# Patch embedding, iterated pseudo-inverse attention and a top-two expert mixture

A Trainium2 kernel in raw Bass, and a series of changes to it. Each change is traced through the code, then its result is given.

The kernel takes 64 series in 8 blocks of 8, cuts each into 45 patches, and works in three phases on five engine programs joined only by semaphores. The first phase embeds and normalises the patches and forms the softmax matrices and their Gram products; the second runs six polynomial steps per block towards a pseudo-inverse, applies it and projects the result onto `resid`. The third phase normalises `resid`, gates eight experts, keeps the best two weights per row in `wt`, and sums the experts into `acc` and finally `outb`. There the tensor engine writes PSUM banks, the scalar engine moves `xnT`, `hT` and `wT` to SBUF, the vector engine gates and mixes, and the sync engine stores. The semaphores of the block loops count upwards over the blocks, so their waits name totals such as `8 * blk` or `16 * blk`.

## The inputs

The reference program's inputs, by name, type and shape:

~~~text
x: float32 [64, 375, 8]
L0_tok_W: float32 [128, 128]
L0_tok_b: float32 [128]
L0_attn_gamma: float32 [128]
L0_attn_beta: float32 [128]
L0_attn_w_qkv: float32 [128, 384]
L0_attn_res_kernel: float32 [8, 1, 33, 1]
L0_attn_w_out: float32 [128, 128]
L0_attn_b_out: float32 [128]
L0_ffn_gate_w: float32 [128, 8]
L0_ffn_gate_b: float32 [8]
L0_ffn_w1: float32 [8, 128, 256]
L0_ffn_b1: float32 [8, 256]
L0_ffn_w2: float32 [8, 256, 128]
L0_ffn_b2: float32 [8, 128]
~~~

## The kernel

This version passes the check below. Parts that the changes do not touch are left out, as marked.

~~~python
import concourse.bass as bass
from concourse import mybir
from contextlib import ExitStack
F32 = mybir.dt.float32
U32 = mybir.dt.uint32
ALU = mybir.AluOpType
ACT = mybir.ActivationFunctionType
AX = mybir.AxisListType
RMAX = bass.bass_isa.ReduceOp.max
B, L, C = 64, 375, 8
PATCH, STRIDE = 16, 8
D = PATCH * C
NP = (L - PATCH) // STRIDE + 1
HEADS, DH = 8, 16
M = D // 2
PAD = -NP % M
KER = 33
ITERS = 6
EXPERTS, HID = 8, 256
EPS = 1e-5
NS = NP + 1
HALF = 64
BB = 8
UN = BB // 2
BLOCKS = B // BB
TT = 120
TILES = BB * NP // TT
BT = TILES * TT
BTP = BT + 8
GR = 4
SL = 2 * UN
NY = NS + DH
BW = SL * NS
PADW = float(PAD) ** 0.5
LAM = 3.0625
MU = LAM / 3.5
S_SCALE = 1.0 / (3.5 * LAM)
T_OUT = 0.6875 * LAM / MU
T_IN = 0.84375 / T_OUT
WARM_A, WARM_B = 1, 5
CN_ME, CN_MO, CN_ROW, CN_COL, CN_EPS, CN_EPS2, CN_IOTA, CN_W = 128, 129, 130, 131, 132, 133, 134, 144
def wait(eng, sem, value):
    if isinstance(value, int) and value <= 0:
        return
    eng.wait_ge(sem, value)
def wait_apart(eng, met, *waits):
    waits = [(s, v if isinstance(v, int) else eng.to_reg(v)) for s, v in waits]
    eng.wait_ge(*met)
    for s, v in waits:
        wait(eng, s, v)
class Steps:
    def __init__(self, eng, sem, per, met):
        self.eng, self.sem, self.per, self.met, self.base, self.k = eng, sem, per, met, 0, 0
    def start(self, block):
        self.base, self.k = block * self.per, 0
    def done(self, ins, apart=False):
        ins.then_inc(self.sem, 1)
        self.k += 1
        if apart:
            wait_apart(self.eng, self.met, (self.sem, self.base + self.k))
        else:
            self.eng.wait_ge(self.sem, self.base + self.k)
    def end(self):
        assert self.k == self.per, self.k
def patch_pieces():
    out = []
    for b in range(BB):
        n = 0
        while n < NP:
            t, p = divmod(b * NP + n, TT)
            c = min(NP - n, TT - p)
            out.append((t, p, b, n, c))
            n += c
    return out
def tower(nc, x, tok_w, tok_b, gamma, beta, w_qkv, res_k, w_out, b_out, gate_w, gate_b, w1, b1, w2, b2,
          consts, scratch, out):
    ctx = ExitStack()
    with ctx:
        def sb(name, shape, dt=F32):
            return ctx.enter_context(nc.sbuf_tensor(name, shape, dt))
        def sem(name):
            return ctx.enter_context(nc.semaphore(name))
        bank = [ctx.enter_context(nc.psum_tensor(f"bank{i}", [128, 512], F32)) for i in range(8)]
# ... lines 84 to 121 left out
        E = [sb(f"E{i}", [128, SL, NS]) for i in range(2)]
        X = [sb(f"X{i}", [128, SL, HALF]) for i in range(2)]
        XT = [sb(f"XT{i}", [128, SL, NY]) for i in range(2)]
# ... lines 125 to 138 left out
        P = [sb(f"P{g}", [128, SL, NS]) for g in range(GR)]
        Y = [sb(f"Y{g}", [128, SL, NS]) for g in range(GR)]
        W = [sb(f"W{g}", [128, SL, NS]) for g in range(GR)]
        PZ = [sb(f"PZ{g}", [128, SL, NS]) for g in range(GR)]
        XTZ = PZ[0:2]
        WZ = [sb(f"WZ{g}", [128, SL, NS]) for g in range(GR)]
        T = [sb(f"T{g}", [128, SL, NS]) for g in range(GR)]
        vblk = sb("vblk", [128, UN, D])
        O = sb("O", [128, UN, D])
        OT = sb("OT", [D, BTP])
# ... lines 149 to 198 left out
        N_WA, N_WB, N_WC = 6, 2, 6
        N_INIT = 11 + 3 * GR
# ... lines 201 to 203 left out
        def over_blocks(eng, body):
            body(0)
            with eng.Fori(1, BLOCKS - 1) as blk:
                body(blk)
            body(BLOCKS - 1)
        def rows3(ap, blk, n):
            return ap[:, bass.ds(blk * n, n), :]
        @block.sync
        def _(sp):
            def load_patches(blk):
                wait(sp, s_pt, blk)
                for t, p, b, n, c in pieces:
                    src = bass.AP(tensor=x.tensor, offset=(blk * BB + b) * (L * C) + n * STRIDE * C,
                                  ap=[[STRIDE * C, c], [1, D]])
                    sp.dma_start(pat[p:p + c, t, :], src).then_inc(s_pat, 16)
# ... lines 219 to 230 left out
            def store(blk):
                sp.wait_ge(s_mix, 8 * blk + 8)
                sp.dma_start(out_rows[bass.ds(blk * BT, BT), :].rearrange("(t p) d -> p t d", p=TT),
                             outb[:, :, :]).then_inc(s_out, 16)
# ... lines 235 to 239 left out
        def _(pool):
# ... lines 241 to 250 left out
            def residual(blk):
                pool.wait_ge(s_h0, blk + 1)
                pool.tensor_tensor(out=h0b[:, :, :], in0=h0[:, :, :],
                                   in1=bout_sb[0:TT, :].unsqueeze(1).broadcast_to([TT, TILES, D]),
                                   op=ALU.add).then_inc(s_hb, 1)
                pool.wait_ge(s_hb, blk + 1)
                pool.wait_ge(s_x1, blk + 1)
                pool.tensor_tensor(out=rows3(resid, blk, TILES), in0=h0b[:, :, :], in1=x1[:, :, :],
                                   op=ALU.add).then_inc(s_res, 1)
            def values(blk, g):
                i = blk * GR + g
                pool.wait_ge(s_vals, blk + 1)
                wait(pool, s_g, i - 1)
                src = vals[:, bass.ds(blk * UN, UN), 2 * DH * g:2 * DH * (g + 1)]
                pool.tensor_copy(XT[g % 2][:, :, NS:NY].rearrange("p (u a) d -> p u a d", a=2),
                                 src.rearrange("p u (a d) -> p u a d", a=2)).then_inc(s_vx, 1)
            def scale_rows(blk, g):
                i = blk * GR + g
                pool.wait_ge(s_norm, i + 1)
                wait(pool, s_xt, i - 1)
                pool.tensor_tensor(out=X[g % 2][:, :, 0:NS], in0=E[g % 2][:, :, :],
                                   in1=rx[g % 2][:, :].unsqueeze(2).broadcast_to([128, SL, NS]),
                                   op=ALU.mult).then_inc(s_x, 1)
                pool.tensor_tensor(out=rowsum[:, bass.ds(i * SL, SL)], in0=rs[g % 2][:, :],
                                   in1=ri[g % 2][:, :], op=ALU.mult).then_inc(s_d2, 1)
# ... lines 276 to 278 left out
            def body(blk, more=True):
                for g in range(GR):
                    scale_rows(blk, g)
                    values(blk, g)
                    if g == 2 and more:
                        residual(blk + 1)
# ... lines 285 to 290 left out
            def block_values(blk):
                for g in range(GR):
                    wait(pool, s_r[g], blk)
                    pool.tensor_copy(Y[g][:, :, :], rows3(gram, blk * GR + g, SL)[:, :, NY - NS:NY]).then_inc(s_y[g], 1)
                wait(pool, s_r[GR - 1], blk)
                pool.tensor_copy(vblk[:, :, :], rows3(vals, blk, UN)).then_inc(s_vb, 1)
            def next_p(blk):
                for g in range(GR):
                    wait(pool, s_t[g], ITERS * (blk - 1) + 1)
                    src = rows3(gram, blk * GR + g, SL)
                    scale = lamc[:, 0:1].unsqueeze(2).broadcast_to([128, SL, NS])
                    pool.tensor_tensor(out=P0[g][:, :, :], in0=src[:, :, 0:NS], in1=scale, op=ALU.mult).then_inc(s_p0[g], 1)
                    pool.tensor_tensor(out=P0Z[g][0:HALF, :, :], in0=src[0:HALF, :, 0:NS], in1=scale[0:HALF],
                                       op=ALU.mult).then_inc(s_p0[g], 1)
            block_values(0)
            pool.wait_ge(s_lamc, 1)
# ... lines 307 to 310 left out
        def _(act):
            act.dma_start(cn[:, :], consts).then_inc(s_cn, 16)
            act.dma_start(tokw_sb[:, :], tok_w).then_inc(s_wa, 16)
            act.dma_start(tokb_sb[:, :], tok_b.partition_broadcast(128)).then_inc(s_wa, 16)
# ... lines 315 to 317 left out
            act.dma_start(wqkv_sb[:, :], w_qkv).then_inc(s_wa, 16)
            act.dma_start(wout_sb[:, :], w_out).then_inc(s_wb, 16)
            def patches(blk):
                act.wait_ge(s_pt, blk + 1)
                wait(act, s_h, blk)
                act.activation(patT[:, 0:BT], bank[0][:, 0:BT], ACT.Copy).then_inc(s_patT, 1)
            def roots(blk):
                act.wait_ge(s_mv, blk + 1)
                act.activation(sd[:, 0, :], mv[:, :, 1], ACT.Sqrt, bias=cn[0:TT, CN_EPS:CN_EPS + 1])
                act.activation(sd[:, 1, :], mv[:, :, 1], ACT.Sqrt, bias=cn[0:TT, CN_EPS2:CN_EPS2 + 1],
                               scale=1.0 + EPS).then_inc(s_sd, 1)
            def normed(blk):
                act.wait_ge(s_nt, blk + 1)
                wait(act, s_v, blk)
                act.activation(normT[:, :, 1:NS], bank[0][:, 0:BT].rearrange("p (b n) -> p b n", b=BB),
                               ACT.Identity, bias=bet_sb[:, 0:1], scale=gam_sb[:, 0:1]).then_inc(s_normT, 1)
            def queries_keys(blk):
                q = bank[2][:, 0:BW].rearrange("p (b n) -> p b n", b=BB)
                act.wait_ge(s_q, blk + 1)
                act.activation(qeo[:, :, 0, :], q, ACT.Copy, scale=cn[:, CN_ME:CN_ME + 1]).then_inc(s_qk, 1)
                act.activation(qeo[:, :, 1, :], q, ACT.Copy, scale=cn[:, CN_MO:CN_MO + 1]).then_inc(s_qk, 1)
                act.wait_ge(s_k, blk + 1)
                act.activation(kT[:, :, :], bank[3][:, 0:BW].rearrange("p (b n) -> p b n", b=BB),
                               ACT.Copy).then_inc(s_qk, 1)
            def values(blk):
                act.wait_ge(s_v, blk + 1)
                act.activation(rows3(vals, blk, UN), bank[0][:, :].rearrange("p (u d) -> p u d", u=UN),
                               ACT.Copy).then_inc(s_vals, 1)
            def exps(i, b):
                act.wait_ge(s_sub, i + 1)
                act.activation(E[b][:, :, :], E[b][:, :, :], ACT.Exp).then_inc(s_ex, 1)
            turned = bank[6][:, :].rearrange("p (s n) -> p s n", s=SL)[:, :, 0:NS]
            def xt_out(i, b):
                act.wait_ge(s_xt, i + 1)
                wait(act, s_cs, i - 1)
                wait(act, s_g, i - 1)
                act.activation(XT[b][:, :, 0:NS], turned, ACT.Copy).then_inc(s_xte, 1)
            def xt_over_zeros(i, b):
                act.activation(XTZ[b][0:HALF, :, :], turned[0:HALF], ACT.Copy).then_inc(s_xz, 1)
            def gram_out(i):
                act.wait_ge(s_g, i + 1)
                act.activation(rows3(gram, i, SL), bank[7][:, 0:SL * NY].rearrange("p (s n) -> p s n", s=SL),
                               ACT.Copy).then_inc(s_gram, 1)
            act.wait_ge(s_cn, 16)
            act.wait_ge(s_wa, 16 * N_WA)
# ... lines 363 to 369 left out
            exps(0, 0)
            def body(blk, first=False, more=True, ahead=True):
                for g in range(GR):
                    i, late = blk * GR + g, not (first and g == 0)
# ... lines 374 to 397 left out
            xt_out(last, last % 2)
            xt_over_zeros(last, last % 2)
            gram_out(last)
            act.wait_ge(s_b1t, 1)
            act.activation(b1_sb[:, :], bank[6][:, 0:2 * EXPERTS], ACT.Copy).then_inc(s_b1, 1)
            act.wait_ge(s_lamc, 1)
            def first_p(blk):
                for g in range(GR):
                    src = rows3(gram, blk * GR + g, SL)
                    act.activation(P0[g][:, :, :], src[:, :, 0:NS], ACT.Copy, scale=lamc[:, 0:1]).then_inc(s_p0[g], 1)
                    act.activation(P0Z[g][0:HALF, :, :], src[0:HALF, :, 0:NS], ACT.Copy,
                                   scale=lamc[0:HALF, 0:1]).then_inc(s_p0[g], 1)
            def over_zeros(src, dst, sem_in, sem_out, count):
                for g in range(GR):
                    act.wait_ge(sem_in[g], count)
                    act.activation(dst[g][0:HALF, :, :], src[g][0:HALF, :, :], ACT.Copy).then_inc(sem_out[g], 1)
            def attention_rows(blk):
                act.wait_ge(s_ot, blk + 1)
                act.activation(OT[:, 0:BT].rearrange("p (b n) -> p b n", b=BB),
                               bank[4][:, :].rearrange("p (b n) -> p b n", b=BB)[:, :, 1:NS],
                               ACT.Copy).then_inc(s_OT, 1)
            def b_body(blk, before=True):
                over_zeros(W, WZ, s_w, s_wz, blk * ITERS + 1)
                if before:
                    attention_rows(blk - 1)
                over_zeros(P, PZ, s_p, s_pz, blk * ITERS + 1)
                with act.Fori(1, ITERS) as k:
                    over_zeros(W, WZ, s_w, s_wz, blk * ITERS + k + 1)
                    over_zeros(P, PZ, s_p, s_pz, blk * ITERS + k + 1)
            first_p(0)
            b_body(0, False)
            with act.Fori(1, BLOCKS) as blk:
                b_body(blk)
            attention_rows(BLOCKS - 1)
            def root2(blk):
                act.wait_ge(s_mv2, blk + 1)
                act.activation(sd2[:, :], mv2[:, :, 1], ACT.Sqrt, bias=cn[0:TT, CN_EPS:CN_EPS + 1]).then_inc(s_sd2, 1)
            def xn_out(blk):
                act.wait_ge(s_xnt, blk + 1)
                wait(act, s_up, 16 * blk)
                act.activation(xnT[:, 0:BT], bank[0][:, 0:BT], ACT.Copy).then_inc(s_xnT, 1)
            def relus(blk, e):
                for f in range(2):
                    j = blk * 16 + 2 * e + f
                    act.wait_ge(s_up, j + 1)
                    wait(act, s_dn, blk * 8 + e - 1)
                    act.activation(hT[e % 2][f][:, 0:BT], bank[4 + f][:, 0:BT], ACT.Relu,
                                   bias=b1_sb[:, 2 * e + f:2 * e + f + 1]).then_inc(s_hT, 1)
            def gate_exp(blk):
                act.wait_ge(s_dl, blk + 1)
                act.activation(ex[:, :, :], dl[:, :, :], ACT.Exp).then_inc(s_exg, 1)
            root2(0)
            xn_out(0)
            gate_exp(0)
            def c_body(blk, more=True):
                relus(blk, 0)
                relus(blk, 1)
                act.wait_ge(s_wtt, blk + 1)
                act.activation(wT[:, 0:BT], bank[2][0:EXPERTS, 0:BT], ACT.Copy).then_inc(s_wT, 1)
                relus(blk, 2)
                relus(blk, 3)
                if more:
                    root2(blk + 1)
                for e in range(4, EXPERTS):
                    relus(blk, e)
                if more:
                    xn_out(blk + 1)
                    gate_exp(blk + 1)
            c_body(0)
            with act.Fori(1, BLOCKS - 1) as blk:
                c_body(blk)
            c_body(BLOCKS - 1, False)
        @block.vector
        def _(dve):
            for bk in bank:
                dve.memset(bk[:, :], 0.0).then_inc(s_psum, 1)
            dve.memset(kpad[:, :], 0.0).then_inc(s_kpad, 1)
            dve.wait_ge(s_kraw, 16)
            dve.wait_ge(s_kpad, 1)
            first = NP - KER // 2
# ... lines 478 to 482 left out
            def ln_stats(src, st, m, chain):
                for t in range(TILES):
                    ins = dve.bn_stats(st[:, t, :], src(t))
                chain.done(ins, True)
                for t in range(TILES):
                    ins = dve.bn_aggr(m[:, t, :], st[:, t, :])
                return ins
            def ln_apply(dst, src, m, r):
                for t in range(TILES):
                    ins = dve.tensor_scalar(dst[:, t, :], src(t), m[:, t, 0:1], r[:, t:t + 1],
                                            ALU.subtract, ALU.mult)
                return ins
            def embed(blk):
                a1.start(blk)
                dve.wait_ge(s_h, blk + 1)
                wait(dve, s_res, blk)
                dve.tensor_tensor(out=h0[:, :, :],
                                  in0=bank[1][0:TT, 0:TILES * D].rearrange("p (t d) -> p t d", t=TILES),
                                  in1=tokb_sb[0:TT, :].unsqueeze(1).broadcast_to([TT, TILES, D]),
                                  op=ALU.add).then_inc(s_h0, 1)
                dve.wait_ge(s_h0, blk + 1)
                ln_stats(lambda t: h0[:, t, :], stats, mv, a1).then_inc(s_mv, 1)
            def norms(blk):
                dve.wait_ge(s_sd, blk + 1)
                a1.done(dve.reciprocal(rstd[:, :, :], sd[:, :, :]))
                ln_apply(x1, lambda t: h0[:, t, :], mv, rstd[:, 0, :]).then_inc(s_x1, 1)
                wait(dve, s_nt, blk)
                ln_apply(nm, lambda t: h0[:, t, :], mv, rstd[:, 1, :]).then_inc(s_nm, 1)
                a1.end()
            def subtract(i, b):
                S = bank[4 + b][:, 0:BW].rearrange("p (s n) -> p s n", s=SL)
                dve.wait_ge(s_s, i + 1)
                dve.reduce_max(mx[b][:, :], S, AX.X).then_inc(s_mx, 1)
                dve.wait_ge(s_mx, i + 1)
                wait(dve, s_x, i - 1)
                dve.tensor_tensor(out=E[b][:, :, :], in0=S,
                                  in1=mx[b][:, :].unsqueeze(2).broadcast_to([128, SL, NS]),
                                  op=ALU.subtract).then_inc(s_sub, 1)
            def normalise(i, b):
                e = E[b]
                a2.start(i)
                dve.wait_ge(s_ex, i + 1)
                wait(dve, s_d2, i - 1)
                a2.done(dve.reduce_sum(r0[:, :], e[:, :, :], AX.X))
                a2.done(dve.scalar_tensor_tensor(out=rs[b][:, :], in0=e[:, :, 0], scalar=float(PAD - 1),
                                                 in1=r0[:, :], op0=ALU.mult, op1=ALU.add))
                a2.done(dve.reciprocal(ri[b][:, :], rs[b][:, :]))
                a2.done(dve.tensor_scalar(rx[b][:, :], ri[b][:, :], cn[:, CN_ROW:CN_ROW + 1], None, ALU.mult))
                dve.tensor_scalar(e[:, :, 0], e[:, :, 0], PADW, None, ALU.mult).then_inc(s_norm, 1)
                a2.end()
            def columns(i, b):
                dve.wait_ge(s_xte, i + 1)
                dve.reduce_sum(cs0[:, :], XT[b][:, :, 0:NS], AX.X).then_inc(s_c0, 1)
                dve.wait_ge(s_c0, i + 1)
                dve.scalar_tensor_tensor(out=colsum[:, bass.ds(i * SL, SL)], in0=XT[b][:, :, 0],
                                         scalar=PADW - 1.0, in1=cs0[:, :], op0=ALU.mult,
                                         op1=ALU.add).then_inc(s_cs, 1)
                dve.wait_ge(s_cs, i + 1)
            def body(blk, first=False, more=True):
                for g in range(GR):
                    i = blk * GR + g
                    normalise(i, g % 2)
                    if more or g < 3:
                        subtract(i + 1, (g + 1) % 2)
                    if not (first and g == 0):
                        columns(i - 1, (g - 1) % 2)
                    if more and g == 0:
                        embed(blk + 1)
                    if more and g == 1:
                        norms(blk + 1)
# ... lines 553 to 567 left out
            dve.wait_ge(s_dmax, 1)
            dve.tensor_scalar(den[:, 0:1], cmax[:, :], cn[:, CN_COL:CN_COL + 1], None, ALU.mult).then_inc(s_den, 1)
            dve.wait_ge(s_den2, 1)
            dve.tensor_tensor(out=dprod[:, :], in0=den2[:, 0:1], in1=den2[:, 1:2], op=ALU.mult).then_inc(s_dmax, 1)
            dve.wait_ge(s_dmax, 2)
            dve.reciprocal(drec[:, :], dprod[:, :]).then_inc(s_dmax, 1)
            dve.wait_ge(s_dmax, 3)
            dve.tensor_scalar(lamc[:, :], drec[:, :], LAM, None, ALU.mult).then_inc(s_lamc, 1)
            dve.wait_ge(s_band, 16 * 2)
            for lo, hi in halves:
                dve.tensor_scalar(bands[lo:hi, :, :], band[lo:hi, :, ::-1], LAM, None, ALU.mult).then_inc(s_bands, 1)
            def psum3(k, n):
                return bank[k][:, 0:SL * n].rearrange("p (s n) -> p s n", s=SL)
            def step(blk, k, src):
                c = blk * ITERS + k
                for g in range(GR):
                    dve.wait_ge(s_pp[g], c + 1)
                    dve.scalar_tensor_tensor(out=W[g][:, :, :], in0=psum3(g, NS), scalar=S_SCALE,
                                             in1=src[g][:, :, :], op0=ALU.mult, op1=ALU.subtract).then_inc(s_w[g], 1)
                    dve.wait_ge(s_w[g], c + 1)
                    dve.scalar_tensor_tensor(out=T[g][:, :, :], in0=src[g][:, :, :], scalar=T_IN, in1=W[g][:, :, :],
                                             op0=ALU.mult, op1=ALU.subtract).then_inc(s_t[g], 1)
                for g in range(GR):
                    dve.wait_ge(s_ww[g], c + 1)
                    dve.wait_ge(s_t[g], c + 1)
                    dve.scalar_tensor_tensor(out=P[g][:, :, :], in0=T[g][:, :, :], scalar=T_OUT, in1=psum3(g, NS),
                                             op0=ALU.mult, op1=ALU.subtract).then_inc(s_p[g], 1)
            def h1(blk):
                dve.wait_ge(s_pr, blk + 1)
                r = rows3(resid, blk, TILES)
                dve.tensor_tensor(out=r, in0=bank[5][0:TT, 0:TILES * D].rearrange("p (t d) -> p t d", t=TILES),
                                  in1=r, op=ALU.add).then_inc(s_h1, 1)
            def attention_out(blk):
                for g in range(GR):
                    dve.wait_ge(s_r[g], blk + 1)
                    dve.tensor_scalar(
                        O[:, :, 2 * DH * g:2 * DH * (g + 1)].rearrange("p u (a d) -> p u a d", a=2),
                        bank[4 + g][:, 0:BW].rearrange("p (u a n) -> p u a n", u=UN, a=2)[:, :, :, NS - DH:NS],
                        1.0 / LAM, None, ALU.mult).then_inc(s_o[g], 1)
            def b_body(blk, before=True):
                step(blk, 0, P0)
                if before:
                    h1(blk - 1)
                with dve.Fori(1, ITERS) as k:
                    step(blk, k, P)
                attention_out(blk)
            b_body(0, False)
            with dve.Fori(1, BLOCKS) as blk:
                b_body(blk)
            h1(BLOCKS - 1)
            dve.wait_ge(s_h1, BLOCKS)
            c1 = Steps(dve, s_d3, 2, (s_cn, 16))
            c2 = Steps(dve, s_d4, 8, (s_cn, 16))
            def third_stats(blk):
                c1.start(blk)
                r = rows3(resid, blk, TILES)
                ln_stats(lambda t: r[:, t, :], stats2, mv2, c1).then_inc(s_mv2, 1)
            def third_norm(blk):
                r = rows3(resid, blk, TILES)
                dve.wait_ge(s_sd2, blk + 1)
                c1.done(dve.reciprocal(rstd2[:, :], sd2[:, :]))
                wait(dve, s_xnt, blk)
                ln_apply(xn, lambda t: r[:, t, :], mv2, rstd2).then_inc(s_xn, 1)
                c1.end()
            def every(ap, n):
                return ap.unsqueeze(2).broadcast_to([TT, TILES, n])
            def gate(blk):
                c2.start(blk)
                dve.wait_ge(s_gt, blk + 1)
                c2.done(dve.tensor_tensor(
                    out=lg[:, :, :], in0=bank[1][0:TT, 0:TILES * EXPERTS].rearrange("p (t e) -> p t e", t=TILES),
                    in1=gb_sb[0:TT, :].unsqueeze(1).broadcast_to([TT, TILES, EXPERTS]), op=ALU.add), True)
                for t in range(TILES):
                    ins = dve.max(top[:, t, :], lg[:, t, :])
                c2.done(ins)
                dve.tensor_tensor(out=dl[:, :, :], in0=lg[:, :, :], in1=every(top[:, :, 0], EXPERTS),
                                  op=ALU.subtract).then_inc(s_dl, 1)
                for t in range(TILES):
                    ins = dve.max_index(topi[:, t, :], top[:, t, :], lg[:, t, :])
                c2.done(ins)
                c2.done(dve.tensor_copy(topf[:, :, :], topi[:, :, :]))
                places = cn[0:TT, CN_IOTA:CN_IOTA + EXPERTS].unsqueeze(1).broadcast_to([TT, TILES, EXPERTS])
                dve.tensor_tensor(out=oh1[:, :, :], in0=places, in1=every(topf[:, :, 0], EXPERTS), op=ALU.is_equal)
                c2.done(dve.tensor_tensor(out=oh2[:, :, :], in0=places, in1=every(topf[:, :, 1], EXPERTS),
                                          op=ALU.is_equal))
                c2.done(dve.tensor_tensor(out=oh1[:, :, :], in0=oh1[:, :, :], in1=oh2[:, :, :], op=ALU.add))
                dve.wait_ge(s_exg, blk + 1)
                c2.done(dve.tensor_tensor(out=em[:, :, :], in0=ex[:, :, :], in1=oh1[:, :, :], op=ALU.mult))
                dve.reduce_sum(es[:, :], em[:, :, :], AX.X).then_inc(s_es, 1)
                dve.wait_ge(s_es, blk + 1)
                c2.done(dve.reciprocal(er[:, :], es[:, :]))
                c2.end()
            def gate_weights(blk):
                wait(dve, s_mix, 8 * blk)
                dve.tensor_tensor(out=wt[:, :, :], in0=em[:, :, :], in1=every(er[:, :], EXPERTS),
                                  op=ALU.mult).then_inc(s_wt, 1)
            def add_bias(blk):
                dve.wait_ge(s_b2, blk + 1)
                dve.wait_ge(s_mix, 8 * blk + 4)
                dve.tensor_tensor(out=acc[:, :, :], in0=bank[3][0:TT, 0:TILES * D].rearrange("p (t d) -> p t d", t=TILES),
                                  in1=acc[:, :, :], op=ALU.add).then_inc(s_acc, 1)
            def mix(blk, e):
                j = blk * EXPERTS + e
                dve.wait_ge(s_dn, j + 1)
                before = acc
                if e == 0:
                    dve.wait_ge(s_wt, blk + 1)
                    before = rows3(resid, blk, TILES)
                elif e == 4:
                    dve.wait_ge(s_acc, blk + 1)
                else:
                    dve.wait_ge(s_mix, j)
                dst = acc
                if e == EXPERTS - 1:
                    dst = outb
                    wait(dve, s_out, 16 * blk)
                y = bank[6 + e % 2][0:TT, 0:TILES * D].rearrange("p (t d) -> p t d", t=TILES)
                for t in range(TILES):
                    ins = dve.scalar_tensor_tensor(out=dst[:, t, :], in0=y[:, t, :], scalar=wt[:, t, e:e + 1],
                                                   in1=before[:, t, :], op0=ALU.mult, op1=ALU.add)
                ins.then_inc(s_mix, 1)
            third_stats(0)
            third_norm(0)
            gate(0)
            gate_weights(0)
            def c_body(blk, more=True):
                mix(blk, 0)
                if more:
                    third_stats(blk + 1)
                for e in range(1, 4):
                    mix(blk, e)
                add_bias(blk)
                if more:
                    third_norm(blk + 1)
                for e in range(4, 7):
                    mix(blk, e)
                if more:
                    gate(blk + 1)
                mix(blk, 7)
                if more:
                    gate_weights(blk + 1)
            c_body(0)
            with dve.Fori(1, BLOCKS - 1) as blk:
                c_body(blk)
            c_body(BLOCKS - 1, False)
        @block.tensor
        def _(pe):
            def mm(out, lhsT, rhs, start=True, stop=True):
                return pe.matmul(out, lhsT, rhs, start=start, stop=stop, skip_group_check=True)
            met = (s_cn, 16)
            pe.wait_ge(s_psum, 8)
            pe.wait_ge(s_init, N_INIT)
            pe.wait_ge(s_cn, 16)
            def patches(blk):
                pe.wait_ge(s_pat, 16 * len(pieces) * blk + 16 * len(pieces))
                wait(pe, s_vals, blk)
                for t in range(TILES):
                    ins = pe.transpose(bank[0][:, t * TT:(t + 1) * TT], pat[:, t, :], ident[0:TT, 0:TT])
                ins.then_inc(s_pt, 1)
            def embed(blk):
                pe.wait_ge(s_patT, blk + 1)
                wait(pe, s_h0, blk)
                for t in range(TILES):
                    ins = mm(bank[1][:, t * D:(t + 1) * D], patT[:, t * TT:t * TT + 128], tokw_sb[:, :])
                ins.then_inc(s_h, 1)
            def normed(blk):
                pe.wait_ge(s_nm, blk + 1)
                for t in range(TILES):
                    ins = pe.transpose(bank[0][:, t * TT:(t + 1) * TT], nm[:, t, :], ident[0:TT, 0:TT])
                ins.then_inc(s_nt, 1)
            def qkv(blk):
                pe.wait_ge(s_normT, blk + 1)
                rhs = normT[:, :, 0:NS]
                mm(bank[2][:, 0:BW].rearrange("p (b n) -> p b n", b=BB), wqkv_sb[:, 0:D], rhs).then_inc(s_q, 1)
                mm(bank[3][:, 0:BW].rearrange("p (b n) -> p b n", b=BB), wqkv_sb[:, D:2 * D], rhs).then_inc(s_k, 1)
                for u in range(UN):
                    ins = mm(bank[0][:, u * D:(u + 1) * D], normT[:, 2 * u:2 * u + 2, :].rearrange("p b n -> p (b n)"),
                             wqkv_sb[:, 2 * D:3 * D])
                ins.then_inc(s_v, 1)
            def scores(blk, g):
                i = blk * GR + g
                if g == 0:
                    pe.wait_ge(s_qk, 3 * blk + 3)
                wait(pe, s_sub, i - 1)
                r = slice(32 * g, 32 * g + 32)
                for b in range(BB):
                    for a, (lo, hi) in enumerate(halves):
                        ins = pe.matmul(bank[4 + g % 2][lo:hi, b * NS:(b + 1) * NS], qeo[r, b, a, :], kT[r, b, :],
                                        start=True, stop=True, skip_group_check=True, tile_position=(32 * g, lo))
                ins.then_inc(s_s, 1)
            def turn(i, b):
                pe.wait_ge(s_x, i + 1)
                wait(pe, s_xz, i)
                for u in range(UN):
                    ins = pe.transpose(bank[6][:, u * 128:(u + 1) * 128],
                                       X[b][:, 2 * u:2 * u + 2, :].rearrange("p b n -> p (b n)"), ident)
                ins.then_inc(s_xt, 1)
            def pair(out_bank, s, n, t, tz, rhs, **flags):
                mm(out_bank[0:NS, s * n:(s + 1) * n], tz[:, s, :], rhs, **flags)
                return mm(out_bank[HALF:HALF + NS, s * n:(s + 1) * n], t[HALF:128, s, 0:NS], rhs[HALF:128, :], **flags)
            def products(i, b):
                wait_apart(pe, met, (s_xz, i + 1), (s_vx, i + 1), (s_gram, i))
                for s in range(SL):
                    ins = pair(bank[7], s, NY, XT[b], XTZ[b], XT[b][:, s, :])
                ins.then_inc(s_g, 1)
            def keep_warm():
                for _ in range(WARM_A):
                    mm(bank[3][:, 0:3 * D], ident, wqkv_sb[:, :])
# ... lines 776 to 781 left out
            scores(0, 0)
            def body(blk, first=False, more=True, ahead=True):
                for g in range(GR):
                    i, late = blk * GR + g, not (first and g == 0)
# ... lines 786 to 812 left out
            pe.wait_ge(s_wb, 16)
            pe.transpose(bank[6][:, 0:2 * EXPERTS], b1_rows[:, :], ident[0:16, 0:16]).then_inc(s_b1t, 1)
            for _ in range(WARM_B):
                mm(bank[5][:, :], ident, w1_sb[:, 0:2, :].rearrange("p e f -> p (e f)"))
            def squares(g, t, tz):
                for s in range(SL):
                    ins = pair(bank[g], s, NS, t, tz, t[:, s, :])
                return ins
            def p_squares(blk, k):
                for g in range(GR):
                    wait_apart(pe, met, (s_pz[g], blk * ITERS + k))
                    squares(g, P[g], PZ[g]).then_inc(s_pp[g], 1)
            def w_squares(blk, k):
                for g in range(GR):
                    wait_apart(pe, met, (s_wz[g], blk * ITERS + k + 1))
                    squares(g, W[g], WZ[g]).then_inc(s_ww[g], 1)
            def first_squares(blk):
                for g in range(GR):
                    wait_apart(pe, met, (s_p0[g], 2 * blk + 2))
                    squares(g, P0[g], P0Z[g]).then_inc(s_pp[g], 1)
            def turn_out(blk):
                for g in range(GR):
                    pe.wait_ge(s_o[g], blk + 1)
                for u in range(UN):
                    ins = pe.transpose(bank[4][:, u * 128:(u + 1) * 128], O[:, u, :], ident)
                ins.then_inc(s_ot, 1)
            def project(blk):
                pe.wait_ge(s_OT, blk + 1)
                for t in range(TILES):
                    ins = mm(bank[5][:, t * D:(t + 1) * D], OT[:, t * TT:t * TT + 128], wout_sb[:, :])
                ins.then_inc(s_pr, 1)
            def results(blk):
                for g in range(GR):
                    wait_apart(pe, met, (s_pz[g], ITERS * blk + ITERS), (s_y[g], blk + 1), (s_vb, blk + 1),
                               (s_h1, blk), (s_o[g], blk))
                    for s in range(SL):
                        pair(bank[4 + g], s, NS, P[g], PZ[g], Y[g][:, s, :], start=(s == 0), stop=False)
                    for lo, hi in halves:
                        for a in range(2):
                            h = 2 * g + a
                            dst = bank[4 + g][lo:hi, 0:BW].rearrange("p (u a n) -> p u a n", u=UN, a=2)
                            ins = mm(dst[:, :, a, NS - DH:NS], bands[lo:hi, h, :], vblk[lo:hi, :, h * DH:(h + 1) * DH],
                                     start=False, stop=True)
                    ins.then_inc(s_r[g], 1)
            def b_body(blk, before=True):
                first_squares(blk)
                if before:
                    turn_out(blk - 1)
                w_squares(blk, 0)
                if before:
                    project(blk - 1)
                with pe.Fori(1, ITERS) as k:
                    p_squares(blk, k)
                    w_squares(blk, k)
                results(blk)
            pe.wait_ge(s_bands, 2)
            pe.wait_ge(s_psum, 8 + GR)
            b_body(0, False)
            with pe.Fori(1, BLOCKS) as blk:
                b_body(blk)
            turn_out(BLOCKS - 1)
            project(BLOCKS - 1)
            def third_norm(blk):
                pe.wait_ge(s_xn, blk + 1)
                for t in range(TILES):
                    ins = pe.transpose(bank[0][:, t * TT:(t + 1) * TT], xn[:, t, :], ident[0:TT, 0:TT])
                ins.then_inc(s_xnt, 1)
            def gate(blk):
                pe.wait_ge(s_xnT, blk + 1)
                for t in range(TILES):
                    ins = mm(bank[1][:, t * EXPERTS:(t + 1) * EXPERTS], xnT[:, t * TT:t * TT + 128], gw_sb[:, :])
                ins.then_inc(s_gt, 1)
            def up(blk, e):
                for f in range(2):
                    wait(pe, s_hT, blk * 16 + 2 * e + f - 1)
                    mm(bank[4 + f][:, 0:BT], w1_sb[:, e, f * 128:(f + 1) * 128], xnT[:, 0:BT]).then_inc(s_up, 1)
            def weights(blk):
                pe.wait_ge(s_wt, blk + 1)
                for t in range(TILES):
                    ins = pe.transpose(bank[2][0:EXPERTS, t * TT:(t + 1) * TT], wt[:, t, :], ident[0:TT, 0:TT])
                ins.then_inc(s_wtt, 1)
            def second_bias(blk):
                pe.wait_ge(s_wT, blk + 1)
                wait(pe, s_acc, blk)
                for t in range(TILES):
                    ins = mm(bank[3][:, t * D:(t + 1) * D], wT[:, t * TT:t * TT + 128], b2_sb[:, :])
                ins.then_inc(s_b2, 1)
            def down(blk, e):
                j = blk * EXPERTS + e
                pe.wait_ge(s_hT, 2 * j + 2)
                wait(pe, s_mix, j - 1)
                for t in range(TILES):
                    for f in range(2):
                        ins = mm(bank[6 + e % 2][:, t * D:(t + 1) * D], hT[e % 2][f][:, t * TT:t * TT + 128],
                                 w2_sb[:, 2 * e + f, :], start=(f == 0), stop=(f == 1))
                ins.then_inc(s_dn, 1)
            third_norm(0)
            gate(0)
            def c_body(blk, more=True):
                up(blk, 0)
                up(blk, 1)
                down(blk, 0)
                weights(blk)
                up(blk, 2)
                second_bias(blk)
                down(blk, 1)
                for e in range(3, EXPERTS):
                    up(blk, e)
                    if more and e == 6:
                        third_norm(blk + 1)
                    down(blk, e - 1)
                if more:
                    gate(blk + 1)
                down(blk, EXPERTS - 1)
            c_body(0)
            with pe.Fori(1, BLOCKS - 1) as blk:
                c_body(blk)
            c_body(BLOCKS - 1, False)
_INS = ['x', 'L0_tok_W', 'L0_tok_b', 'L0_attn_gamma', 'L0_attn_beta', 'L0_attn_w_qkv', 'L0_attn_res_kernel',
        'L0_attn_w_out', 'L0_attn_b_out', 'L0_ffn_gate_w', 'L0_ffn_gate_b', 'L0_ffn_w1', 'L0_ffn_b1',
        'L0_ffn_w2', 'L0_ffn_b2']
def shape_constants():
    import numpy as np
    cn = np.zeros((128, CN_W), np.float32)
    cn[:, 0:128] = np.eye(128)
    p = np.arange(128)
# ... lines 939 to 946 left out
def kernel(**inputs):
# ... lines 948 to 952 left out
    for name in _INS:
        a = _np.ascontiguousarray(inputs[name])
        arrays[f"in_{name}"] = a
        args.append(nc.dram_tensor(f"in_{name}", a.shape, F32, kind="ExternalInput").ap())
    arrays["in_consts"] = shape_constants()
    consts = nc.dram_tensor("in_consts", (128, CN_W), F32, kind="ExternalInput").ap()
    scratch = nc.dram_tensor("scratch", (HEADS, 2 * NP + 1), F32, kind="Internal").ap()
    out = nc.dram_tensor("out", (B, NP, D), F32, kind="ExternalOutput").ap()
# ... lines 961 to 964 left out
~~~

## The check

Each version is built for the chip and then run in the instruction-level simulator with its race detector on. The run must end, and the outputs must be finite and agree with the reference within bounds. A version can fail by a data race (a PSUM bank conflict among them), a semaphore race, a deadlock, NaN or inf, wrong values, a read of memory that it has not written, or a refusal by the build. The simulator fills memory that was never written with NaN and refuses most reads of bytes that still belong to an earlier tile.

## Change 1, to the kernel above

~~~diff
--- before.py
+++ after.py
@@ -434,7 +434,6 @@
                 act.activation(sd2[:, :], mv2[:, :, 1], ACT.Sqrt, bias=cn[0:TT, CN_EPS:CN_EPS + 1]).then_inc(s_sd2, 1)
             def xn_out(blk):
                 act.wait_ge(s_xnt, blk + 1)
-                wait(act, s_up, 16 * blk)
                 act.activation(xnT[:, 0:BT], bank[0][:, 0:BT], ACT.Copy).then_inc(s_xnT, 1)
             def relus(blk, e):
                 for f in range(2):
@@ -443,26 +442,23 @@
                     wait(act, s_dn, blk * 8 + e - 1)
                     act.activation(hT[e % 2][f][:, 0:BT], bank[4 + f][:, 0:BT], ACT.Relu,
                                    bias=b1_sb[:, 2 * e + f:2 * e + f + 1]).then_inc(s_hT, 1)
-            def gate_exp(blk):
+            root2(0)
+            xn_out(0)
+            def c_body(blk, more=True):
+                relus(blk, 0)
                 act.wait_ge(s_dl, blk + 1)
                 act.activation(ex[:, :, :], dl[:, :, :], ACT.Exp).then_inc(s_exg, 1)
-            root2(0)
-            xn_out(0)
-            gate_exp(0)
-            def c_body(blk, more=True):
-                relus(blk, 0)
                 relus(blk, 1)
                 act.wait_ge(s_wtt, blk + 1)
                 act.activation(wT[:, 0:BT], bank[2][0:EXPERTS, 0:BT], ACT.Copy).then_inc(s_wT, 1)
-                relus(blk, 2)
-                relus(blk, 3)
+                for e in range(2, 6):
+                    relus(blk, e)
                 if more:
                     root2(blk + 1)
-                for e in range(4, EXPERTS):
-                    relus(blk, e)
+                relus(blk, 6)
+                relus(blk, 7)
                 if more:
                     xn_out(blk + 1)
-                    gate_exp(blk + 1)
             c_body(0)
             with act.Fori(1, BLOCKS - 1) as blk:
                 c_body(blk)
@@ -618,12 +614,10 @@
             dve.wait_ge(s_h1, BLOCKS)
             c1 = Steps(dve, s_d3, 2, (s_cn, 16))
             c2 = Steps(dve, s_d4, 8, (s_cn, 16))
-            def third_stats(blk):
+            def third_norm(blk):
                 c1.start(blk)
                 r = rows3(resid, blk, TILES)
                 ln_stats(lambda t: r[:, t, :], stats2, mv2, c1).then_inc(s_mv2, 1)
-            def third_norm(blk):
-                r = rows3(resid, blk, TILES)
                 dve.wait_ge(s_sd2, blk + 1)
                 c1.done(dve.reciprocal(rstd2[:, :], sd2[:, :]))
                 wait(dve, s_xnt, blk)
@@ -634,6 +628,7 @@
             def gate(blk):
                 c2.start(blk)
                 dve.wait_ge(s_gt, blk + 1)
+                wait(dve, s_mix, 8 * blk)
                 c2.done(dve.tensor_tensor(
                     out=lg[:, :, :], in0=bank[1][0:TT, 0:TILES * EXPERTS].rearrange("p (t e) -> p t e", t=TILES),
                     in1=gb_sb[0:TT, :].unsqueeze(1).broadcast_to([TT, TILES, EXPERTS]), op=ALU.add), True)
@@ -656,16 +651,14 @@
                 dve.reduce_sum(es[:, :], em[:, :, :], AX.X).then_inc(s_es, 1)
                 dve.wait_ge(s_es, blk + 1)
                 c2.done(dve.reciprocal(er[:, :], es[:, :]))
-                c2.end()
-            def gate_weights(blk):
-                wait(dve, s_mix, 8 * blk)
                 dve.tensor_tensor(out=wt[:, :, :], in0=em[:, :, :], in1=every(er[:, :], EXPERTS),
                                   op=ALU.mult).then_inc(s_wt, 1)
-            def add_bias(blk):
+                c2.end()
+            def start_sum(blk):
                 dve.wait_ge(s_b2, blk + 1)
-                dve.wait_ge(s_mix, 8 * blk + 4)
-                dve.tensor_tensor(out=acc[:, :, :], in0=bank[3][0:TT, 0:TILES * D].rearrange("p (t d) -> p t d", t=TILES),
-                                  in1=acc[:, :, :], op=ALU.add).then_inc(s_acc, 1)
+                dve.tensor_tensor(out=acc[:, :, :],
+                                  in0=bank[3][0:TT, 0:TILES * D].rearrange("p (t d) -> p t d", t=TILES),
+                                  in1=rows3(resid, blk, TILES), op=ALU.add).then_inc(s_acc, 1)
             def mix(blk, e):
                 j = blk * EXPERTS + e
                 dve.wait_ge(s_dn, j + 1)
@@ -684,28 +677,18 @@
                 y = bank[6 + e % 2][0:TT, 0:TILES * D].rearrange("p (t d) -> p t d", t=TILES)
                 for t in range(TILES):
                     ins = dve.scalar_tensor_tensor(out=dst[:, t, :], in0=y[:, t, :], scalar=wt[:, t, e:e + 1],
-                                                   in1=before[:, t, :], op0=ALU.mult, op1=ALU.add)
+                                                   in1=acc[:, t, :], op0=ALU.mult, op1=ALU.add)
                 ins.then_inc(s_mix, 1)
-            third_stats(0)
             third_norm(0)
-            gate(0)
-            gate_weights(0)
             def c_body(blk, more=True):
-                mix(blk, 0)
-                if more:
-                    third_stats(blk + 1)
-                for e in range(1, 4):
+                gate(blk)
+                start_sum(blk)
+                for e in range(6):
                     mix(blk, e)
-                add_bias(blk)
                 if more:
                     third_norm(blk + 1)
-                for e in range(4, 7):
-                    mix(blk, e)
-                if more:
-                    gate(blk + 1)
+                mix(blk, 6)
                 mix(blk, 7)
-                if more:
-                    gate_weights(blk + 1)
             c_body(0)
             with dve.Fori(1, BLOCKS - 1) as blk:
                 c_body(blk)
@@ -911,19 +894,17 @@
             def c_body(blk, more=True):
                 up(blk, 0)
                 up(blk, 1)
+                weights(blk)
                 down(blk, 0)
-                weights(blk)
-                up(blk, 2)
                 second_bias(blk)
-                down(blk, 1)
-                for e in range(3, EXPERTS):
+                for e in range(2, EXPERTS):
                     up(blk, e)
-                    if more and e == 6:
-                        third_norm(blk + 1)
                     down(blk, e - 1)
                 if more:
+                    third_norm(blk + 1)
+                down(blk, EXPERTS - 1)
+                if more:
                     gate(blk + 1)
-                down(blk, EXPERTS - 1)
             c_body(0)
             with pe.Fori(1, BLOCKS - 1) as blk:
                 c_body(blk)
~~~

This change moves the gating of each block to the start of `c_body`, seeds `acc` with residual plus bias in `start_sum`, and drops the `s_up` wait from `xn_out`. Two things are to be checked: whether every `mix` reads `acc` only after a wait that covers its last writer, and whether every `up(blk, e)` has finished reading `xnT` before `xn_out(blk + 1)` overwrites it.

`start_sum(blk)` writes `acc` and signals with `.then_inc(s_acc, 1)`. The next vector instructions belong to `mix(blk, 0)`, where `in1=acc[:, t, :]` now serves every expert and `before` feeds nothing. In front of them stand two waits: `s_dn` at `j + 1`, raised by `down(blk, 0)`, which the tensor engine issues before `second_bias(blk)`, and `s_wt` at `blk + 1`, raised inside `gate(blk)`, one instruction before the write of `acc`.

Neither count covers `start_sum`. The Trainium skill's VectorE page warns that on that engine a read right after a write, with no semaphore between them, can return stale data, so `mix(0, 0)` reads `acc` in a race with its writer. `mix(blk, 4)` has a second fault: it waits on `s_acc`, not on `s_mix` for `mix(blk, 3)`. It comes four experts later.

Each `up(blk, e)` adds 2 to `s_up`, 16 a block. `relus(blk, 7)` waits for 16 * blk + 16 and precedes `xn_out(blk + 1)`, so `xnT` is safe. The version falls on `acc`.

Verdict: it fails with a data race.

Result: the version failed with a data race.

~~~text
RaceCondition: Single-core race (core 0)
READ(acc) without proper synchronization with prior op WRITE(acc) which is DVE instruction #1065, but this READ is only synchronized with DVE instructions through #1064.
Prior Instruction I-1776 : DVE TensorTensor wait:S[s_b2]>=1 out=[dt.float32@acc_set:[[384, 120], [1, 384]]] in=[dt.float32@bank3_set:[[512, 120], [1, 384]], dt.float32@resid_set:[[3072, 120], [1, 384]]] op=AluOpType.add  update:S[s_acc]++1
[cut]
~~~

## Change 2, to the kernel above

~~~diff
--- before.py
+++ after.py
@@ -434,7 +434,6 @@
                 act.activation(sd2[:, :], mv2[:, :, 1], ACT.Sqrt, bias=cn[0:TT, CN_EPS:CN_EPS + 1]).then_inc(s_sd2, 1)
             def xn_out(blk):
                 act.wait_ge(s_xnt, blk + 1)
-                wait(act, s_up, 16 * blk)
                 act.activation(xnT[:, 0:BT], bank[0][:, 0:BT], ACT.Copy).then_inc(s_xnT, 1)
             def relus(blk, e):
                 for f in range(2):
@@ -443,26 +442,23 @@
                     wait(act, s_dn, blk * 8 + e - 1)
                     act.activation(hT[e % 2][f][:, 0:BT], bank[4 + f][:, 0:BT], ACT.Relu,
                                    bias=b1_sb[:, 2 * e + f:2 * e + f + 1]).then_inc(s_hT, 1)
-            def gate_exp(blk):
+            root2(0)
+            xn_out(0)
+            def c_body(blk, more=True):
+                relus(blk, 0)
                 act.wait_ge(s_dl, blk + 1)
                 act.activation(ex[:, :, :], dl[:, :, :], ACT.Exp).then_inc(s_exg, 1)
-            root2(0)
-            xn_out(0)
-            gate_exp(0)
-            def c_body(blk, more=True):
-                relus(blk, 0)
                 relus(blk, 1)
                 act.wait_ge(s_wtt, blk + 1)
                 act.activation(wT[:, 0:BT], bank[2][0:EXPERTS, 0:BT], ACT.Copy).then_inc(s_wT, 1)
-                relus(blk, 2)
-                relus(blk, 3)
+                for e in range(2, 6):
+                    relus(blk, e)
                 if more:
                     root2(blk + 1)
-                for e in range(4, EXPERTS):
-                    relus(blk, e)
+                relus(blk, 6)
+                relus(blk, 7)
                 if more:
                     xn_out(blk + 1)
-                    gate_exp(blk + 1)
             c_body(0)
             with act.Fori(1, BLOCKS - 1) as blk:
                 c_body(blk)
@@ -618,12 +614,10 @@
             dve.wait_ge(s_h1, BLOCKS)
             c1 = Steps(dve, s_d3, 2, (s_cn, 16))
             c2 = Steps(dve, s_d4, 8, (s_cn, 16))
-            def third_stats(blk):
+            def third_norm(blk):
                 c1.start(blk)
                 r = rows3(resid, blk, TILES)
                 ln_stats(lambda t: r[:, t, :], stats2, mv2, c1).then_inc(s_mv2, 1)
-            def third_norm(blk):
-                r = rows3(resid, blk, TILES)
                 dve.wait_ge(s_sd2, blk + 1)
                 c1.done(dve.reciprocal(rstd2[:, :], sd2[:, :]))
                 wait(dve, s_xnt, blk)
@@ -656,25 +650,20 @@
                 dve.reduce_sum(es[:, :], em[:, :, :], AX.X).then_inc(s_es, 1)
                 dve.wait_ge(s_es, blk + 1)
                 c2.done(dve.reciprocal(er[:, :], es[:, :]))
-                c2.end()
-            def gate_weights(blk):
-                wait(dve, s_mix, 8 * blk)
                 dve.tensor_tensor(out=wt[:, :, :], in0=em[:, :, :], in1=every(er[:, :], EXPERTS),
                                   op=ALU.mult).then_inc(s_wt, 1)
-            def add_bias(blk):
+                c2.end()
+            def start_sum(blk):
                 dve.wait_ge(s_b2, blk + 1)
-                dve.wait_ge(s_mix, 8 * blk + 4)
-                dve.tensor_tensor(out=acc[:, :, :], in0=bank[3][0:TT, 0:TILES * D].rearrange("p (t d) -> p t d", t=TILES),
-                                  in1=acc[:, :, :], op=ALU.add).then_inc(s_acc, 1)
+                dve.tensor_tensor(out=acc[:, :, :],
+                                  in0=bank[3][0:TT, 0:TILES * D].rearrange("p (t d) -> p t d", t=TILES),
+                                  in1=rows3(resid, blk, TILES), op=ALU.add).then_inc(s_acc, 1)
             def mix(blk, e):
                 j = blk * EXPERTS + e
                 dve.wait_ge(s_dn, j + 1)
-                before = acc
                 if e == 0:
+                    dve.wait_ge(s_acc, blk + 1)
                     dve.wait_ge(s_wt, blk + 1)
-                    before = rows3(resid, blk, TILES)
-                elif e == 4:
-                    dve.wait_ge(s_acc, blk + 1)
                 else:
                     dve.wait_ge(s_mix, j)
                 dst = acc
@@ -684,28 +673,18 @@
                 y = bank[6 + e % 2][0:TT, 0:TILES * D].rearrange("p (t d) -> p t d", t=TILES)
                 for t in range(TILES):
                     ins = dve.scalar_tensor_tensor(out=dst[:, t, :], in0=y[:, t, :], scalar=wt[:, t, e:e + 1],
-                                                   in1=before[:, t, :], op0=ALU.mult, op1=ALU.add)
+                                                   in1=acc[:, t, :], op0=ALU.mult, op1=ALU.add)
                 ins.then_inc(s_mix, 1)
-            third_stats(0)
             third_norm(0)
-            gate(0)
-            gate_weights(0)
             def c_body(blk, more=True):
-                mix(blk, 0)
-                if more:
-                    third_stats(blk + 1)
-                for e in range(1, 4):
+                gate(blk)
+                start_sum(blk)
+                for e in range(6):
                     mix(blk, e)
-                add_bias(blk)
                 if more:
                     third_norm(blk + 1)
-                for e in range(4, 7):
-                    mix(blk, e)
-                if more:
-                    gate(blk + 1)
+                mix(blk, 6)
                 mix(blk, 7)
-                if more:
-                    gate_weights(blk + 1)
             c_body(0)
             with dve.Fori(1, BLOCKS - 1) as blk:
                 c_body(blk)
@@ -911,19 +890,17 @@
             def c_body(blk, more=True):
                 up(blk, 0)
                 up(blk, 1)
+                weights(blk)
                 down(blk, 0)
-                weights(blk)
-                up(blk, 2)
                 second_bias(blk)
-                down(blk, 1)
-                for e in range(3, EXPERTS):
+                for e in range(2, EXPERTS):
                     up(blk, e)
-                    if more and e == 6:
-                        third_norm(blk + 1)
                     down(blk, e - 1)
                 if more:
+                    third_norm(blk + 1)
+                down(blk, EXPERTS - 1)
+                if more:
                     gate(blk + 1)
-                down(blk, EXPERTS - 1)
             c_body(0)
             with pe.Fori(1, BLOCKS - 1) as blk:
                 c_body(blk)
~~~

This change moves gating to the start of `c_body`, seeds `acc` in `start_sum`, and removes the `s_up` wait in `xn_out` and the `s_mix` wait before `wt` is written. Two things are to be checked: whether `mix(blk - 1, 7)` has finished reading `wt` and `acc` before `gate(blk)` and `start_sum(blk)` overwrite them, and whether `xnT` is overwritten only after every `up` of its block.

`mix(blk - 1, 7)` is three instructions, one per tile, that read `wt[:, t, e:e + 1]` and `acc[:, t, :]` and write `outb`. `gate(blk)` follows on the same engine. Its sum into `lg` is closed by `c2.done`, which waits on `s_d4`, and seven more such steps come before `wt` is written. The Trainium skill's PSUM page calls the vector queue strict FIFO, so `lg` stands behind the three reads and its wait passes only after them.

`start_sum(blk)` is later still. It waits for `s_b2`, raised by `second_bias(blk)` after `s_wT`, which rests on `s_wtt` and that on the new `s_wt`. Both overwrites follow the reads.

For `xnT`, `up(blk, e)` issues two matmuls, each adding 1 to `s_up`: 16 a block. In `relus(blk, 7)` with `f` at 1, `j` is 16 * blk + 15, and `act.wait_ge(s_up, j + 1)` asks for all sixteen. `xn_out(blk + 1)` is issued after that wait on the scalar engine, so the dropped wait was already covered.

Verdict: it passes the check.

Result: the version passed the check.

## Change 3, on top of change 2

~~~diff
--- before.py
+++ after.py
@@ -628,6 +628,7 @@
             def gate(blk):
                 c2.start(blk)
                 dve.wait_ge(s_gt, blk + 1)
+                wait(dve, s_mix, 8 * blk)
                 c2.done(dve.tensor_tensor(
                     out=lg[:, :, :], in0=bank[1][0:TT, 0:TILES * EXPERTS].rearrange("p (t e) -> p t e", t=TILES),
                     in1=gb_sb[0:TT, :].unsqueeze(1).broadcast_to([TT, TILES, EXPERTS]), op=ALU.add), True)
~~~

This change adds a wait for `s_mix` to reach `8 * blk` near the start of the vector engine's `gate`. Two things are to be checked: whether all increments up to `8 * blk` come from `mix` calls that do not depend on `gate(blk)`, and whether the writes of `wt` and `acc` for a block stay ordered after the reads in `mix(blk - 1, 7)`.

`s_mix` is raised once per `mix`, on the instruction of the last tile, so block `blk - 1` brings it to 8 * blk. On the vector engine `mix(blk - 1, 6)` and `mix(blk - 1, 7)` are issued before `gate(blk)`. They need `s_dn` at 8 * blk - 1 and 8 * blk, from `down` calls that the tensor engine issues before its own `gate(blk)`. Those need `s_hT` at 16 * blk - 2 and 16 * blk, from `relus` calls ahead of `xn_out(blk)`. No link waits for `s_dl`, `s_wt` or `s_acc` of block `blk`, so the count arrives. In block 0 the value is 0 and no wait is emitted.

`mix(blk - 1, 7)` reads `wt` and `acc` in three instructions, and the third carries the increment. The Trainium skill's TensorE page gives the vector queue as strict FIFO, so the count at 8 * blk stands behind all three reads. The wait comes before the sum into `lg`; the write of `wt` and `start_sum(blk)` follow it in program order. Both writes stay behind the reads.

Verdict: it passes the check.

Result: the version passed the check.
